# A change to a kernel

A Trainium2 kernel in raw Bass. Each change is traced through the code before it is run; then its result is given, and at the end why.

## The kernel

This version passes the check below.

~~~python
import concourse.bass as bass
from concourse import mybir
from contextlib import ExitStack
LOOKED_UP = 7
CHUNKS = 8
def split_tables(rows):
    fit = [i for i, n in enumerate(rows) if n == min(rows) and n % CHUNKS == 0 and n // CHUNKS <= 128]
    looked_up = fit[:LOOKED_UP]
    return [i for i in range(len(rows)) if i not in looked_up], looked_up
def dlrm_tower_kernel(nc, r_dram, ids_dram, tables, w1_pairs_dram, w1_bottom_dram, b1_dram, w2_dram, b2_dram,
                      w3_dram, y_dram):
    fp32, fp32r, fp16, i32 = mybir.dt.float32, mybir.dt.float32r, mybir.dt.float16, mybir.dt.int32
    ALU = mybir.AluOpType
    ACT = mybir.ActivationFunctionType
    BATCH, NTAB = ids_dram.shape
    D = r_dram.shape[1]
    NF = NTAB + 1
    GATHERED, LOOKUPS = split_tables([t.shape[0] for t in tables])
    NX = len(LOOKUPS)
    NGF = 1 + len(GATHERED)
    ROWS = tables[LOOKUPS[0]].shape[0]
    RP = ROWS // CHUNKS
    FP = 32
    TB = 128
    TILES = BATCH // TB
    SG = TB // FP
    NQ = TB // SG
    HALF = NF // 2
    KC = HALF + 1
    CH = 3
    KR = KC * NF // CH
    H1 = w1_bottom_dram.shape[1]
    H2 = w2_dram.shape[1]
    O1, O2 = H1 // 128, H2 // 128
    OB = O1 // 2
    GRP = 4
    GROUPS = [list(range(a, min(a + GRP, NGF))) for a in range(0, NGF, GRP)]
    NG = len(GROUPS)
    ALL = [(t, g) for t in range(TILES) for g in range(NG)]
    LAG = 1
    EARLY = NX - LAG
    UQ = 8
    UNITS = NQ // UQ
    BANK = 512
    ctx = ExitStack()
    with ctx:
        def sb(name, shape, dt=fp32):
            return ctx.enter_context(nc.sbuf_tensor(name, shape, dt))
        def sem(name):
            return ctx.enter_context(nc.semaphore(name))
        ids_all = sb("ids_all", [TB, TILES, NTAB], i32)
        ids_half = sb("ids_half", [TB, TILES, NX], fp16)
        raw = sb("raw", [TB, TILES, NGF, D])
        feat_t = sb("feat_t", [D, TILES, NQ, SG, FP])
        gram = sb("gram", [128, NQ, KC])
        pairs = sb("pairs", [TB, KC, FP])
        packed = sb("packed", [TB, KC, NF])
        pairs_t = sb("pairs_t", [KR, CH, TB])
        w1_pairs = sb("w1_pairs", [KR, CH, H1])
        w1_bottom = sb("w1_bottom", [D, H1])
        w2 = sb("w2", [128, O1, H2])
        w3 = sb("w3", [128, O2])
        b1 = sb("b1", [128, O1])
        b2 = sb("b2", [128, O2])
        h1 = sb("h1", [128, O1, TB])
        h2 = sb("h2", [128, O2, TB])
        y_row = sb("y_row", [1, BATCH])
        ident = sb("ident", [128, 128])
        ident_half = sb("ident_half", [128, 128], fp16)
        second = sb("second", [128, UQ, HALF], i32)
        row_int = sb("row_int", [RP, CHUNKS], i32)
        row_no = sb("row_no", [RP, CHUNKS])
        act_warm = sb("act_warm", [128, 1])
        NSTAGE = 3
        table = [sb(f"table{i}", [RP, CHUNKS * D]) for i in range(NSTAGE)]
        high = [sb(f"high{i}", [RP, CHUNKS * D], fp32r) for i in range(2)]
        low = [sb(f"low{i}", [RP, CHUNKS * D], fp32r) for i in range(2)]
        ids_row = [sb(f"ids_row{i}", [RP, BATCH]) for i in range(2)]
        onehot = [sb(f"onehot{i}", [RP, CHUNKS, BATCH], fp32r) for i in range(2)]
        turn = [ctx.enter_context(nc.psum_tensor(f"turn{i}", [128, BANK], fp32)) for i in range(2)]
        dots = [ctx.enter_context(nc.psum_tensor(f"dots{i}", [128, UQ, 128], fp32)) for i in range(2)]
        acc = [ctx.enter_context(nc.psum_tensor(f"acc{i}", [128, BANK], fp32)) for i in range(2)]
        def bank(i):
            return dots[i][:, 0:BANK // 128, :].rearrange("p a b -> p (a b)")
        ids_in = sem("ids_in")
        bottom_in = sem("bottom_in")
        table_in = [sem(f"table_in{i}") for i in range(NSTAGE)]
        tower_in = sem("tower_in")
        group_in = [sem(f"group_in{t}_{g}") for t, g in ALL]
        pool_set = sem("pool_set")
        ident_ready = sem("ident_ready")
        mask_quadrant = sem("mask_quadrant")
        lookup_consts = sem("lookup_consts")
        mask_ready = sem("mask_ready")
        padding_ready = sem("padding_ready")
        high_ready = sem("high_ready")
        low_ready = sem("low_ready")
        ids_spread = sem("ids_spread")
        ids_row_ready = sem("ids_row_ready")
        onehot_ready = sem("onehot_ready")
        looked_up = sem("looked_up")
        lookup_copied = sem("lookup_copied")
        turned = sem("turned")
        group_copied = sem("group_copied")
        unit_done = sem("unit_done")
        first_copied = sem("first_copied")
        folded = sem("folded")
        pairs_ready = sem("pairs_ready")
        packed_ready = sem("packed_ready")
        pairs_turned = sem("pairs_turned")
        pairs_t_ready = sem("pairs_t_ready")
        acc1_done = sem("acc1_done")
        h1_act = sem("h1_act")
        h1_dve = sem("h1_dve")
        acc2_done = sem("acc2_done")
        h2_ready = sem("h2_ready")
        y_done = sem("y_done")
        y_ready = sem("y_ready")
        y_out = sem("y_out")
        TOWER = 6 * 16
        acc2 = [dots[i][:, BANK // 128:, :].rearrange("p a b -> p (a b)")[:, 0:TB] for i in range(2)]
        acc3 = dots[0][0:1, BANK // 128, 0:TB]
        def groups_beside(t):
            return range(max(EARLY, (t + 1) * NG), min((t + 2) * NG, len(ALL)))
        block = ctx.enter_context(nc.Block())
        @block.sync
        def _(sp):
            def load_table(x):
                source = tables[LOOKUPS[x]].rearrange("(p c) d -> p (c d)", c=CHUNKS)
                sp.dma_start(table[x % NSTAGE][:], source).then_inc(table_in[x % NSTAGE], 16)
            sp.dma_start(ids_all[:], ids_dram.rearrange("(t p) f -> p t f", p=TB)).then_inc(ids_in, 16)
            for x in range(NSTAGE):
                load_table(x)
            sp.dma_start(raw[:, :, 0, :], r_dram.rearrange("(t p) d -> p t d", p=TB)).then_inc(bottom_in, 16)
            for x in range(NSTAGE, NX):
                sp.wait_ge(low_ready, x - NSTAGE + 1)
                load_table(x)
            sp.dma_start(w1_pairs[:], w1_pairs_dram.rearrange("(c k) n -> k c n", c=CH)).then_inc(tower_in, 16)
            sp.dma_start(w1_bottom[:], w1_bottom_dram).then_inc(tower_in, 16)
            sp.dma_start(w2[:], w2_dram.rearrange("(c p) n -> p c n", p=128)).then_inc(tower_in, 16)
            with nc.allow_non_contiguous_dma(reason="one column of a few hundred values, once"):
                sp.dma_start(w3[:], w3_dram.rearrange("(c p) one -> p (c one)", p=128)).then_inc(tower_in, 16)
                sp.dma_start(b1[:], b1_dram.rearrange("(c p) -> p c", p=128)).then_inc(tower_in, 16)
                sp.dma_start(b2[:], b2_dram.rearrange("(c p) -> p c", p=128)).then_inc(tower_in, 16)
            sp.wait_ge(y_ready, TILES)
            sp.dma_start(y_dram, y_row[:]).then_inc(y_out, 16)
            sp.wait_ge(y_out, 16)
        @block.gpsimd
        def _(pool):
            nc.gpsimd.memset(ident[:], 1.0)
            nc.gpsimd.memset(second[0:FP], 1).then_inc(pool_set, 1)
            pool.wait_ge(pool_set, 1)
            nc.gpsimd.affine_select(out=ident[:], in_=ident[:], compare_op=ALU.is_equal, fill=0.0, base=0,
                                    pattern=[[-1, 128]], channel_multiplier=1).then_inc(ident_ready, 1)
            nc.gpsimd.iota(row_int[:], pattern=[[1, CHUNKS]], base=0, channel_multiplier=CHUNKS).then_inc(ident_ready, 1)
            nc.gpsimd.affine_select(out=second[0:FP], in_=second[0:FP], compare_op=ALU.is_gt, fill=0.0, base=0,
                                    pattern=[[0, UQ], [-1, HALF]], channel_multiplier=1).then_inc(pool_set, 1)
            pool.wait_ge(pool_set, 2)
            nc.gpsimd.affine_select(out=second[0:FP], in_=second[0:FP], compare_op=ALU.is_ge, fill=0.0, base=HALF,
                                    pattern=[[0, UQ], [1, HALF]], channel_multiplier=-1).then_inc(mask_quadrant, 1)
            pool.wait_ge(ids_in, 16)
            for k, (t, g) in enumerate(ALL):
                for f in GROUPS[g]:
                    if f > 0:
                        i = GATHERED[f - 1]
                        nc.gpsimd.indirect_dma_start(
                            out=raw[:, t, f, :], out_offset=None, in_=tables[i],
                            in_offset=bass.IndirectOffsetOnAxis(ap=ids_all[:, t, i:i + 1], axis=0),
                        ).then_inc(group_in[k], 16)
        @block.scalar
        def _(act):
            nc.scalar.activation(act_warm[:], nc.const_aps.tensor(0.0, (128, 1)), ACT.Relu)
            def take_high(x):
                act.wait_ge(table_in[x % NSTAGE], 16 * (x // NSTAGE + 1))
                if x >= 2:
                    act.wait_ge(looked_up, x - 1)
                nc.scalar.copy(high[x % 2][:], table[x % NSTAGE][:]).then_inc(high_ready, 1)
            def copy_ids_row(x):
                act.wait_ge(ids_spread, x + 1)
                if x >= 2:
                    act.wait_ge(onehot_ready, CHUNKS * (x - 1))
                nc.scalar.copy(ids_row[x % 2][:], bank(x % 2)[0:RP, :]).then_inc(ids_row_ready, 1)
            def copy_lookup(x):
                act.wait_ge(looked_up, x + 1)
                nc.scalar.copy(feat_t[:, :, :, :, NGF + x].rearrange("d t q s -> d t s q"),
                               acc[x % 2][:].rearrange("d (t s q) -> d t s q", t=TILES, s=SG)).then_inc(lookup_copied, 1)
            def copy_group(k):
                t, g = ALL[k]
                fs = GROUPS[g]
                act.wait_ge(turned, k + 1)
                nc.scalar.copy(feat_t[:, t, :, :, fs[0]:fs[-1] + 1].rearrange("d q s f -> d f s q"),
                               turn[k % 2][:, 0:len(fs) * TB].rearrange("d (f s q) -> d f s q", s=SG, q=NQ),
                               ).then_inc(group_copied, 1)
            def copy_first(t, u):
                act.wait_ge(unit_done, t * UNITS + u + 1)
                for s in range(SG):
                    own = slice(s * FP, (s + 1) * FP)
                    nc.scalar.copy(gram[own, u * UQ:(u + 1) * UQ, :],
                                   dots[u % 2][own, :, s * NF:s * NF + KC]).then_inc(first_copied, 1)
            def relu1(t):
                act.wait_ge(acc1_done, 2 * t + 1)
                for o in range(OB):
                    last = nc.scalar.activation(h1[:, o, :], acc[0][:, o * TB:(o + 1) * TB], ACT.Relu,
                                                bias=b1[:, o:o + 1])
                last.then_inc(h1_act, 1)
            def relu2(t):
                for o in range(O2):
                    act.wait_ge(acc2_done, t * O2 + o + 1)
                    nc.scalar.activation(h2[:, o, :], acc2[o], ACT.Relu, bias=b2[:, o:o + 1]).then_inc(h2_ready, 1)
            for x in range(2):
                take_high(x)
                copy_ids_row(x)
            for x in range(NX):
                copy_lookup(x)
                if x + 2 < NX:
                    take_high(x + 2)
                    copy_ids_row(x + 2)
                if x >= LAG:
                    copy_group(x - LAG)
            for k in range(EARLY, NG):
                copy_group(k)
            act.wait_ge(tower_in, TOWER)
            for t in range(TILES):
                for u in range(UNITS):
                    copy_first(t, u)
                if t > 0:
                    relu2(t - 1)
                for k in groups_beside(t):
                    copy_group(k)
                relu1(t)
            relu2(TILES - 1)
        @block.vector
        def _(dve):
            nc.vector.memset(feat_t[:, :, :, :, NF:FP], 0.0).then_inc(padding_ready, 1)
            dve.wait_ge(ids_in, 16)
            dve.wait_ge(ident_ready, 2)
            for x, i in enumerate(LOOKUPS):
                nc.vector.tensor_copy(ids_half[:, :, x:x + 1], ids_all[:, :, i:i + 1])
            nc.vector.tensor_copy(row_no[:], row_int[:])
            nc.vector.tensor_copy(ident_half[:], ident[:]).then_inc(lookup_consts, 1)
            for x in range(NX):
                dve.wait_ge(high_ready, x + 1)
                nc.vector.tensor_tensor(low[x % 2][:], table[x % NSTAGE][:], high[x % 2][:].bitcast(fp32),
                                        ALU.subtract).then_inc(low_ready, 1)
                dve.wait_ge(ids_row_ready, x + 1)
                if x == 0:
                    dve.wait_ge(lookup_consts, 1)
                if x >= 2:
                    dve.wait_ge(looked_up, x - 1)
                for c in range(CHUNKS):
                    nc.vector.tensor_scalar(onehot[x % 2][:, c, :], ids_row[x % 2][:], row_no[:, c:c + 1], None,
                                            ALU.is_equal).then_inc(onehot_ready, 1)
            dve.wait_ge(mask_quadrant, 1)
            for s in range(1, SG):
                nc.vector.tensor_copy(second[s * FP:(s + 1) * FP], second[0:FP]).then_inc(mask_ready, 1)
            dve.wait_ge(mask_ready, SG - 1)
            def fold(t, u):
                for s in range(SG):
                    own = slice(s * FP, (s + 1) * FP)
                    dve.wait_ge(first_copied, (t * UNITS + u) * SG + s + 1)
                    last = nc.vector.copy_predicated(gram[own, u * UQ:(u + 1) * UQ, 0:HALF], second[own],
                                                     dots[u % 2][own, :, s * NF + KC:(s + 1) * NF])
                last.then_inc(folded, 1)
            def copy_y(t):
                dve.wait_ge(y_done, t + 1)
                nc.vector.tensor_copy(y_row[:, t * TB:(t + 1) * TB], acc3).then_inc(y_ready, 1)
            dve.wait_ge(tower_in, TOWER)
            for t in range(TILES):
                for u in range(UNITS):
                    fold(t, u)
                dve.wait_ge(folded, (t + 1) * UNITS)
                nc.vector.transpose(pairs[:], gram[:].rearrange("p q k -> p k q")).then_inc(pairs_ready, 1)
                dve.wait_ge(pairs_ready, t + 1)
                nc.vector.tensor_copy(packed[:], pairs[:, :, 0:NF]).then_inc(packed_ready, 1)
                if t > 0:
                    copy_y(t - 1)
                dve.wait_ge(pairs_turned, t + 1)
                nc.vector.tensor_copy(pairs_t[:].rearrange("k c b -> k (c b)"),
                                      bank(0)[0:KR, 0:CH * TB]).then_inc(pairs_t_ready, 1)
                dve.wait_ge(acc1_done, 2 * t + 2)
                for o in range(OB, O1):
                    at = (o - OB) * TB
                    last = nc.vector.tensor_scalar(h1[:, o, :], acc[1][:, at:at + TB], b1[:, o:o + 1], 0.0,
                                                   ALU.add, ALU.max)
                last.then_inc(h1_dve, 1)
            copy_y(TILES - 1)
        @block.tensor
        def _(pe):
            def spread_ids(x):
                if x >= 2:
                    pe.wait_ge(ids_row_ready, x - 1)
                for t in range(TILES):
                    last = nc.tensor.matmul(bank(x % 2)[0:RP, t * TB:(t + 1) * TB],
                                            ids_half[:, t, x:x + 1].broadcast_to((TB, RP)), ident_half[:],
                                            start=True, stop=True)
                last.then_inc(ids_spread, 1)
            def look_up(x):
                if x >= 2:
                    pe.wait_ge(lookup_copied, x - 1)
                pe.wait_ge(low_ready, x + 1)
                for c in range(CHUNKS):
                    pe.wait_ge(onehot_ready, x * CHUNKS + c + 1)
                    for part in (high, low):
                        last = nc.tensor.matmul(acc[x % 2][:], part[x % 2][:, c * D:(c + 1) * D],
                                                onehot[x % 2][:, c, :], start=(c == 0 and part is high),
                                                stop=(c == CHUNKS - 1 and part is low))
                last.then_inc(looked_up, 1)
            def turn_group(k):
                t, g = ALL[k]
                pe.wait_ge(group_in[k], 16 * (len(GROUPS[g]) - (g == 0)))
                if k == 0:
                    pe.wait_ge(bottom_in, 16)
                if k >= 2:
                    pe.wait_ge(group_copied, k - 1)
                for i, f in enumerate(GROUPS[g]):
                    last = nc.tensor.transpose(turn[k % 2][:, i * TB:(i + 1) * TB], raw[:, t, f, :], ident[:])
                last.then_inc(turned, 1)
            def gram_unit(t, u):
                if t * UNITS + u >= 2:
                    pe.wait_ge(folded, t * UNITS + u - 1)
                for i in range(UQ):
                    q = u * UQ + i
                    last = nc.tensor.matmul(dots[u % 2][:, i, 0:SG * NF],
                                            feat_t[:, t, q].rearrange("d s f -> d (s f)"),
                                            feat_t[:, t, q, :, 0:NF], start=True, stop=True)
                last.then_inc(unit_done, 1)
            def acc1(o):
                return acc[o // OB][:, (o % OB) * TB:(o % OB + 1) * TB]
            def layer1_bottom(t):
                if t > 0:
                    pe.wait_ge(h1_act, t)
                    pe.wait_ge(h1_dve, t)
                for o in range(O1):
                    nc.tensor.matmul(acc1(o), w1_bottom[:, o * 128:(o + 1) * 128],
                                     feat_t[:, t, :, :, 0].rearrange("d q s -> d s q"),
                                     start=(o % OB == 0), stop=False, skip_group_check=True)
            def layer1_pairs(t):
                pe.wait_ge(pairs_t_ready, t + 1)
                for o in range(O1):
                    for c in range(CH):
                        last = nc.tensor.matmul(acc1(o), w1_pairs[:, c, o * 128:(o + 1) * 128], pairs_t[:, c, :],
                                                start=False, stop=(c == CH - 1), skip_group_check=True)
                    if o % OB == OB - 1:
                        last.then_inc(acc1_done, 1)
            def layer2(t):
                pe.wait_ge(folded, (t + 1) * UNITS if t == TILES - 1 else (t + 2) * UNITS - 1)
                pe.wait_ge(h1_act, t + 1)
                for o in range(O2):
                    if o == 1 and t < TILES - 1:
                        pe.wait_ge(folded, (t + 2) * UNITS)
                    for c in range(O1):
                        if o == 0 and c == OB:
                            pe.wait_ge(h1_dve, t + 1)
                        last = nc.tensor.matmul(acc2[o], w2[:, c, o * 128:(o + 1) * 128], h1[:, c, :],
                                                start=(c == 0), stop=(c == O1 - 1))
                    last.then_inc(acc2_done, 1)
            def layer3(t):
                for c in range(O2):
                    pe.wait_ge(h2_ready, t * O2 + c + 1)
                    last = nc.tensor.matmul(acc3, w3[:, c:c + 1], h2[:, c, :], start=(c == 0), stop=(c == O2 - 1))
                last.then_inc(y_done, 1)
            pe.wait_ge(lookup_consts, 1)
            for x in range(2):
                spread_ids(x)
            for x in range(NX):
                look_up(x)
                if x + 2 < NX:
                    spread_ids(x + 2)
                if x >= LAG:
                    turn_group(x - LAG)
            for k in range(EARLY, NG):
                turn_group(k)
            pe.wait_ge(lookup_copied, NX)
            pe.wait_ge(padding_ready, 1)
            pe.wait_ge(ids_row_ready, NX)
            pe.wait_ge(tower_in, TOWER)
            for t in range(TILES):
                pe.wait_ge(group_copied, (t + 1) * NG)
                if t > 1:
                    pe.wait_ge(y_ready, t - 1)
                for u in range(UNITS):
                    gram_unit(t, u)
                layer1_bottom(t)
                if t > 0:
                    layer2(t - 1)
                    layer3(t - 1)
                for k in groups_beside(t):
                    turn_group(k)
                pe.wait_ge(packed_ready, t + 1)
                for c in range(CH):
                    last = nc.tensor.transpose(bank(0)[0:KR, c * TB:(c + 1) * TB],
                                               packed[:].rearrange("b k f -> b (k f)")[:, c * KR:(c + 1) * KR],
                                               ident[:])
                last.then_inc(pairs_turned, 1)
                layer1_pairs(t)
            layer2(TILES - 1)
            layer3(TILES - 1)
def pair_rows(order):
    features = len(order)
    half = features // 2
    rows, places = [], []
    for k in range(half + 1):
        for f in range(features):
            if k < half and k < f <= k + half:
                other = k + half + 1
            elif 1 <= (k - f) % features <= half:
                other = k
            else:
                continue
            a, b = sorted((order[f], order[other]))
            rows.append(a * features - a * (a + 1) // 2 + b - a - 1)
            places.append(k * features + f)
    return rows, places
def kernel(**inputs):
    import numpy as np
    import concourse.bacc as bacc
    from concourse.bass_utils import run_bass_kernel_spmd
    features = np.asarray(inputs["ids"]).shape[1] + 1
    gathered, looked_up = split_tables([np.asarray(inputs[f"tbl_{i}"]).shape[0] for i in range(features - 1)])
    order = [0] + [i + 1 for i in gathered + looked_up]
    n_pairs = features * (features - 1) // 2
    rows, places = pair_rows(order)
    w1 = np.asarray(inputs["W_top1"])
    w1_pairs = np.zeros(((features // 2 + 1) * features, w1.shape[1]), w1.dtype)
    w1_pairs[places] = w1[rows]
    names = ["r_bottom_output", "ids"] + [f"tbl_{i}" for i in range(features - 1)]
    arrays = {n: np.ascontiguousarray(inputs[n]) for n in names}
    arrays["w1_pairs"] = w1_pairs
    arrays["w1_bottom"] = np.ascontiguousarray(w1[n_pairs:])
    for n in ("b_top1", "W_top2", "b_top2", "W_top3"):
        arrays[n] = np.ascontiguousarray(inputs[n])
    nc = bacc.Bacc("TRN2", target_bir_lowering=False, num_devices=1)
    ap = {n: nc.dram_tensor(f"in_{n}", a.shape, mybir.dt.from_np(a.dtype), kind="ExternalInput").ap()
          for n, a in arrays.items()}
    batch = arrays["ids"].shape[0]
    y = nc.dram_tensor("y", (1, batch), mybir.dt.float32, kind="ExternalOutput").ap()
    dlrm_tower_kernel(nc, ap["r_bottom_output"], ap["ids"], [ap[f"tbl_{i}"] for i in range(features - 1)],
                      ap["w1_pairs"], ap["w1_bottom"], ap["b_top1"], ap["W_top2"], ap["b_top2"], ap["W_top3"], y)
    got = run_bass_kernel_spmd(nc, [{f"in_{n}": a for n, a in arrays.items()}], core_ids=[0])
    return got.results[0]["y"].reshape(batch, 1)
~~~

## The check

Each version is built for the chip and then run in the instruction-level simulator with its race detector on. The run must end, and the outputs must be finite and agree with the reference within bounds. A version can fail by a data race, a semaphore race, a deadlock, NaN or inf, wrong values, a read of memory that it has not written, or a refusal by the build. The simulator fills memory that was never written with NaN and refuses most reads of bytes that still belong to an earlier tile.

## Change 1, to the kernel above

~~~diff
--- before.py
+++ after.py
@@ -108,7 +108,8 @@
         pairs_ready = sem("pairs_ready")
         packed_ready = sem("packed_ready")
         pairs_turned = sem("pairs_turned")
-        pairs_t_ready = sem("pairs_t_ready")
+        pairs_t_act = sem("pairs_t_act")
+        pairs_t_dve = sem("pairs_t_dve")
         acc1_done = sem("acc1_done")
         h1_act = sem("h1_act")
         h1_dve = sem("h1_dve")
@@ -225,13 +226,21 @@
                     copy_first(t, u)
                 if t > 0:
                     relu2(t - 1)
-                for k in groups_beside(t):
+                act.wait_ge(pairs_turned, 2 * t + 1)
+                nc.scalar.copy(pairs_t[:, 0, :], bank(0)[0:KR, 0:TB]).then_inc(pairs_t_act, 1)
+                between = groups_beside(t)
+                for k in between[:3]:
                     copy_group(k)
                 relu1(t)
+                for k in between[3:]:
+                    copy_group(k)
             relu2(TILES - 1)
         @block.vector
         def _(dve):
-            nc.vector.memset(feat_t[:, :, :, :, NF:FP], 0.0).then_inc(padding_ready, 1)
+            def clear_padding(t):
+                nc.vector.memset(feat_t[:, t, :, :, NF:FP], 0.0).then_inc(padding_ready, 1)
+            clear_padding(0)
+            clear_padding(1)
             dve.wait_ge(ids_in, 16)
             dve.wait_ge(ident_ready, 2)
             for x, i in enumerate(LOOKUPS):
@@ -268,15 +277,17 @@
             for t in range(TILES):
                 for u in range(UNITS):
                     fold(t, u)
+                if t + 2 < TILES:
+                    clear_padding(t + 2)
                 dve.wait_ge(folded, (t + 1) * UNITS)
                 nc.vector.transpose(pairs[:], gram[:].rearrange("p q k -> p k q")).then_inc(pairs_ready, 1)
                 dve.wait_ge(pairs_ready, t + 1)
                 nc.vector.tensor_copy(packed[:], pairs[:, :, 0:NF]).then_inc(packed_ready, 1)
+                dve.wait_ge(pairs_turned, 2 * t + 2)
+                nc.vector.tensor_copy(pairs_t[:, 1:, :].rearrange("k c b -> k (c b)"),
+                                      bank(1)[0:KR, 0:(CH - 1) * TB]).then_inc(pairs_t_dve, 1)
                 if t > 0:
                     copy_y(t - 1)
-                dve.wait_ge(pairs_turned, t + 1)
-                nc.vector.tensor_copy(pairs_t[:].rearrange("k c b -> k (c b)"),
-                                      bank(0)[0:KR, 0:CH * TB]).then_inc(pairs_t_ready, 1)
                 dve.wait_ge(acc1_done, 2 * t + 2)
                 for o in range(OB, O1):
                     at = (o - OB) * TB
@@ -334,26 +345,29 @@
                     nc.tensor.matmul(acc1(o), w1_bottom[:, o * 128:(o + 1) * 128],
                                      feat_t[:, t, :, :, 0].rearrange("d q s -> d s q"),
                                      start=(o % OB == 0), stop=False, skip_group_check=True)
-            def layer1_pairs(t):
-                pe.wait_ge(pairs_t_ready, t + 1)
-                for o in range(O1):
-                    for c in range(CH):
-                        last = nc.tensor.matmul(acc1(o), w1_pairs[:, c, o * 128:(o + 1) * 128], pairs_t[:, c, :],
-                                                start=False, stop=(c == CH - 1), skip_group_check=True)
-                    if o % OB == OB - 1:
-                        last.then_inc(acc1_done, 1)
+            def layer1_pairs(t, o, chunks):
+                pe.wait_ge(pairs_t_act, t + 1)
+                if chunks[-1] > 0:
+                    pe.wait_ge(pairs_t_dve, t + 1)
+                for c in chunks:
+                    last = nc.tensor.matmul(acc1(o), w1_pairs[:, c, o * 128:(o + 1) * 128], pairs_t[:, c, :],
+                                            start=False, stop=(c == CH - 1), skip_group_check=True)
+                if chunks[-1] == CH - 1 and o % OB == OB - 1:
+                    last.then_inc(acc1_done, 1)
             def layer2(t):
                 pe.wait_ge(folded, (t + 1) * UNITS if t == TILES - 1 else (t + 2) * UNITS - 1)
                 pe.wait_ge(h1_act, t + 1)
-                for o in range(O2):
-                    if o == 1 and t < TILES - 1:
-                        pe.wait_ge(folded, (t + 2) * UNITS)
-                    for c in range(O1):
-                        if o == 0 and c == OB:
-                            pe.wait_ge(h1_dve, t + 1)
-                        last = nc.tensor.matmul(acc2[o], w2[:, c, o * 128:(o + 1) * 128], h1[:, c, :],
-                                                start=(c == 0), stop=(c == O1 - 1))
-                    last.then_inc(acc2_done, 1)
+                for half in range(2):
+                    if half == 1:
+                        pe.wait_ge(h1_dve, t + 1)
+                    for o in range(O2):
+                        if half == 0 and o == 1 and t < TILES - 1:
+                            pe.wait_ge(folded, (t + 2) * UNITS)
+                        for c in range(half * OB, (half + 1) * OB):
+                            last = nc.tensor.matmul(acc2[o], w2[:, c, o * 128:(o + 1) * 128], h1[:, c, :],
+                                                    start=(c == 0), stop=(c == O1 - 1))
+                        if half == 1:
+                            last.then_inc(acc2_done, 1)
             def layer3(t):
                 for c in range(O2):
                     pe.wait_ge(h2_ready, t * O2 + c + 1)
@@ -371,11 +385,11 @@
             for k in range(EARLY, NG):
                 turn_group(k)
             pe.wait_ge(lookup_copied, NX)
-            pe.wait_ge(padding_ready, 1)
             pe.wait_ge(ids_row_ready, NX)
             pe.wait_ge(tower_in, TOWER)
             for t in range(TILES):
                 pe.wait_ge(group_copied, (t + 1) * NG)
+                pe.wait_ge(padding_ready, t + 1)
                 if t > 1:
                     pe.wait_ge(y_ready, t - 1)
                 for u in range(UNITS):
@@ -383,16 +397,25 @@
                 layer1_bottom(t)
                 if t > 0:
                     layer2(t - 1)
+                pe.wait_ge(packed_ready, t + 1)
+                pe.wait_ge(folded, (t + 1) * UNITS)
+                for c in range(CH):
+                    dst = bank(0)[0:KR, 0:TB] if c == 0 else bank(1)[0:KR, (c - 1) * TB:c * TB]
+                    last = nc.tensor.transpose(dst, packed[:].rearrange("b k f -> b (k f)")[:, c * KR:(c + 1) * KR],
+                                               ident[:])
+                    if c != 1:
+                        last.then_inc(pairs_turned, 1)
+                if t > 0:
                     layer3(t - 1)
-                for k in groups_beside(t):
+                between = groups_beside(t)
+                for k in between[:2]:
                     turn_group(k)
-                pe.wait_ge(packed_ready, t + 1)
-                for c in range(CH):
-                    last = nc.tensor.transpose(bank(0)[0:KR, c * TB:(c + 1) * TB],
-                                               packed[:].rearrange("b k f -> b (k f)")[:, c * KR:(c + 1) * KR],
-                                               ident[:])
-                last.then_inc(pairs_turned, 1)
-                layer1_pairs(t)
+                for o in range(O1):
+                    layer1_pairs(t, o, [0])
+                for o in range(O1):
+                    layer1_pairs(t, o, range(1, CH))
+                    for k in between[2 + o:3 + o]:
+                        turn_group(k)
             layer2(TILES - 1)
             layer3(TILES - 1)
 def pair_rows(order):
~~~

### Trace

1. Hunks in order, no judgement.
- Semaphores: `pairs_t_ready` becomes `pairs_t_act` and `pairs_t_dve`.
- ACT: after `relu2(t - 1)` it waits `pairs_turned` 2t+1 and copies `bank(0)` to `pairs_t[:, 0, :]`. Group copies split three before `relu1(t)`, the rest after.
- DVE: the padding memset of `feat_t` is cut per tile: 0 and 1 at the start, t+2 after `fold`.
- DVE: `pairs_t[:, 1:, :]` is copied from `bank(1)` after `pairs_turned` 2t+2. `copy_y(t - 1)` moves below that copy and its increment.
- PE: `layer1_pairs` takes one `o` and a chunk list; `layer2` runs in halves over c, with `h1_dve` awaited at half 1.
- PE loop: a padding wait per tile, transposes moved above `layer3(t - 1)` and spread over `bank(0)` and `bank(1)`, group turns mixed into layer 1.

2. Sizes. `acc` has 512 columns viewed as t, s, q, so TILES = 4, with SG = 4, NQ = 32, UNITS = 4. The input shapes are not printed. Taking 26 tables gives NF = 27, KC = 14, KR = 126, NGF = 20, NG = 5, EARLY = 6. The two-entry `acc2` limits O2 to 2. PSUM holds two `turn` banks, two banks in each `dots[i]`, and two `acc` banks: eight. `bank(i)` is the first bank of `dots[i]`; `acc2[i]` starts the second. `acc3` is partition 0 of `dots[0]`'s second bank, the same bytes as row 0 of `acc2[0]`.

3. Do the `pairs_turned` counts match? `if c != 1: last.then_inc(pairs_turned, 1)` gives two per tile. At t=0, c=0 makes 1 and c=2 makes 2; at t=1, 3 and 4; at t=3, 7 and 8. c=1 and c=2 both go to `bank(1)`, and matmul-type instructions complete in program order on PE, so 2t+2 covers both. ACT reads `bank(0)` while PE writes `bank(1)`: different banks. The counts fit.

4. Can the transposes overwrite gram results? They follow `pe.wait_ge(folded, (t + 1) * UNITS)`. Each fold waits for ACT's `first_copied`, so both readers are covered. `relu2(t-1)` may still read `acc2`, but that is the other bank of each `dots[i]`. At the next tile, gram unit 0 rewrites `bank(0)` only after PE passed `pe.wait_ge(pairs_t_act, t + 1)` and `pe.wait_ge(pairs_t_dve, t + 1)`. That closes it.

5. Is `pairs_t` safe? Chunk 0 waits for ACT, chunks 1 and 2 for DVE as well. Overwrites at t+1 need transposes that PE issues after `layer1_pairs(t)`. `packed` is rewritten only after DVE awaited `pairs_turned` 2t+2, so its readers are finished. DVE's new copy reads one PSUM tensor and writes SBUF fp32; ACT's does likewise. Both are legal.

6. Do the group splits deadlock? `groups_beside` is 6..9, 10..14, 15..19, then empty. At t=1 PE turns 10 and 11 first, 12 after o=0, 13 after o=1, 14 after o=2. Turn 13 needs `group_copied` 12, meaning groups 0..11; turn 14 needs 13, meaning 0..12. ACT copies 10, 11 and 12 before `relu1`, so neither turn needs a copy placed behind `relu1`. ACT's `relu1` needs `acc1_done` after o=OB-1, which PE reaches with OB = 2 or OB = 4. At t=3 nothing is turned. No cycle.

7. Padding: at tile t PE waits `padding_ready` t+1. Tiles 0 and 1 are cleared at the start, tile 2 after fold(0), tile 3 after fold(1). Columns 27..31 are written by nobody else, so the gram weights read cleared bytes.

8. `acc1` groups: the first `layer1_bottom` matmul of each bank starts, and all pair chunks use `start=False`. Running chunk 0 for all o first changes only the order of additions. `acc1_done` comes on the last chunk at o=OB-1 and O1-1, so ACT reads `acc[0]` after every write to that bank.

9. `layer2` halves: `start=(c == 0)` opens `acc2[0]` and `acc2[1]` in separate banks, so neither clears the other's bits. `folded` at 4(t+2)-1 precedes o=0, and 4(t+2) precedes o=1 in half 0. `acc2_done` fires at half 1, so relu2 sees full sums.

10. What did moving `copy_y(t - 1)` remove? Before, DVE did copy_y, then the `pairs_t_ready` increment. PE awaited that in `layer1_pairs(t)`, so every PE instruction after it came after the read of `acc3`. Now the order is `...then_inc(pairs_t_dve, 1)`, then copy_y. Does another wait order the copy before the next write of `dots[0]`'s second bank?

11. Middle trip: layer3(0) runs at t=1 and copy_y(0) follows on DVE. The next writer is gram unit 0 at t=2, behind `pe.wait_ge(y_ready, t - 1)` with value 1. Closed. At t=3 the value is 2, covering copy_y(0) and copy_y(1). Also closed.

12. Last trip: layer3(2) runs inside t=3 and writes `acc3`; DVE's copy_y(2) awaits `y_done` 3 and reads it. PE continues through `layer1_pairs(3, ...)`, leaves the loop, and enters `layer2(3)`. The waits there are `folded` 16, met before the tile-3 transposes, and `h1_act` 4. `h1_act` 4 comes from relu1(3) on ACT, which waits for `acc1_done` 7 from PE. ACT waits on nothing DVE does after copy_y(2).

13. Half 0, o=0, c=0 then writes `acc2[0]` with `start=True`: all partitions of columns 0..127 at `dots[0]`, row 4. Partition 0 of those columns is exactly `acc3`. Does `h1_dve` close it? DVE makes the fourth `h1_dve` after copy_y(2), but PE awaits it only under `if half == 1`, after the half-0 writes. `pairs_t_dve` 4 precedes copy_y(2). `y_ready` is awaited by PE only up to 2, and the final `TILES` count is sync's. Nothing orders the DVE read before the PE write.

14. Would long matmuls make it harmless? DVE probably finishes the copy before layer 1 of tile 3 ends, so numbers may well come out right. That is elapsed time, not a dependency. The Trainium skill's overview says engines run in parallel and synchronise only through semaphores. Its PSUM page adds that a TensorE write beside a VectorE read in one bank and quadrant is a collision.

15. Remaining: h1's first half is rewritten by relu1(t) after `acc1_done`, which follows layer2(t-1) on PE. h2 is rewritten after `acc2_done`, which follows layer3(t-1). Both are ordered.

16. Forecast: semaphore counts, deadlock, legality and values hold. The one fault is the unordered read of `acc3` by copy_y(2) against layer2(3)'s first `acc2[0]` matmul, absent from the schedule by timing only. The race detector should report it as a data race in PSUM.

Verdict before the run: it fails with a data race (chance of passing: 8 in 100).

### Result

The version failed with a data race.

~~~text
PsumBankConflict: PSUM bank conflict (core 0): PE WRITE(dots0) and the earlier DVE READ(dots0) both use PSUM bank 3, partitions 0-31, and nothing orders them: the earlier instruction is DVE instruction #164 and engine PE is only synchronized with DVE instructions through #163.
Prior Instruction I-797 : DVE TensorCopy wait:S[y_done]>=3 out=[dt.float32@y_row_set+256:[[512, 1], [1, 128]]] in=[dt.float32@dots0_set+512:[[1024, 1], [1, 128]]]  update:S[y_ready]++1
Current Instruction I-1481 :  PE Matmult wait:S[h1_act]>=4 out=[dt.float32@dots0_set+512:[[1024, 128], [1, 128]]] in=[dt.float32@h1_set:[[512, 128], [1, 128]], dt.float32@w2_set:[[1024, 128], [1, 128]]] start_tensor_calc=True stop_tensor_calc=False tile_size=(128, 128) tile_position=(0, 0) 
~~~

## Trying a fix

Steps 12 and 13 found this fault. I-797, DVE #164, is copy_y(2) reading acc3 after y_done 3; I-1481 is the first acc2[0] matmul of layer2(3), behind h1_act 4. They share PSUM bank 3, partitions 0-31, and PE's knowledge of DVE ends at #163.

~~~diff
--- before.py
+++ after.py
@@ -417,4 +417,5 @@
                     for k in between[2 + o:3 + o]:
                         turn_group(k)
+            pe.wait_ge(y_ready, TILES - 1)
             layer2(TILES - 1)
             layer3(TILES - 1)
~~~

The third y_ready increment belongs to copy_y(2), so waiting for TILES - 1 = 3 orders that read before layer2(3). No cycle arises: copy_y(2) needs only y_done 3 and pairs_turned 8, both issued earlier by PE. The fourth increment follows y_done 4, hence follows the new wait. Earlier tiles keep their waits before the gram units. A second hidden fault in the short remaining tail is the main risk, and a small one. Chance of passing: 95 in 100.

The patched version passed the check.

The run confirms that the wait removes the reported conflict and that the patched version finishes with accepted outputs; it was not run on a chip. It is a cure: the read must end before the write may start. It gives up only the overlap of `copy_y(2)` with the start of `layer2(3)`, and no part of the change.

## Why change 1 failed

The deciding rule is on the Trainium skill's PSUM page: a TensorE write and a VectorE read of one bank and quadrant need synchronisation.

Before the change, DVE did the copy ahead of the `pairs_t_ready` increment, and `layer1_pairs` awaited that increment, so `layer2` came after the read in the last trip too.

On a chip an overlap raises `PSUM_COLLISION` and spoils the read, and an earlier write loses tile 2's result. Whether timing makes them meet is not run.

The trace in hindsight. The forecast was right. Steps 10 to 13 decided it: the lost cover of `pairs_t_ready`, the guarded middle trips, and the last trip where `acc3` and `acc2[0]` share bytes. The y_row offset 256 in the message is tile 2.

One sentence is false and harmless: step 8 says that running chunk 0 for all `o` first changes the order of additions, but each `acc1(o)` still takes the bottom term and then chunks 0, 1 and 2, and only the interleaving between different `o` changes. Step 2's "Taking 26 tables" and the group numbers and column 27 in steps 6 and 7 rest on a shape not printed; the message does settle O1 = 4 and O2 = 2. Step 14's "probably finishes the copy" is a timing guess. The pass of the patched version settles, for the check, the doubts on deadlock, padding and the split `layer2`; no second fault was named.

To carry over. When a read of a PSUM tile is moved past the semaphore increment that used to follow it, find every later access by another engine to the same bank and quadrant, under whatever name, and check that some wait still orders it after the read. Include the last loop trip and the code after the loop, where per-trip waits no longer run.
